# A change to a kernel

A Trainium2 kernel in raw Bass. Each change is traced through the code before it is run; then its result is given, and at the end why.

## The inputs

From the reference program:

~~~python
kernel_name = 'mk_recurrent_d1_jaxref_r8_1e2448'
~~~

The reference program's inputs, by name, type and shape:

~~~text
L0_attn_hidden_states: float32 [2, 512, 512]
L0_attn_in_proj_w: float32 [18560, 512]
L0_attn_conv_w: float32 [10240, 1, 4]
L0_attn_conv_b: float32 [10240]
L0_attn_dt_bias: float32 [128]
L0_attn_D: float32 [128]
L0_attn_norm_w: float32 [8192]
L0_attn_out_proj_w: float32 [512, 8192]
L0_ffn_w1: int32 [5504, 64]
L0_ffn_s1: float32 [11008]
L0_ffn_w2: int32 [5504, 64]
L0_ffn_s2: float32 [11008]
L0_ffn_w3: int32 [5504, 64]
L0_ffn_s3: float32 [11008]
~~~

## The kernel

This version passes the check below. Parts that the changes do not touch are left out, as marked.

~~~python
from contextlib import ExitStack
import concourse.bass as bass
from concourse import mybir
ALU = mybir.AluOpType
ACT = mybir.ActivationFunctionType
F32 = mybir.dt.float32
R32 = mybir.dt.float32r
I32 = mybir.dt.int32
P = 128
SEQS, SEQ, DIM = 2, 512, 512
KT = DIM // P
HEADS, HD = 128, 64
GROUPS, CHUNK = 8, 128
INTER = HEADS * HD
GCH = INTER // GROUPS
HALF = GCH // 2
GH = HEADS // GROUPS
NC = SEQ // CHUNK
TT = SEQS * SEQ // P
CONVS = GCH // P + 2
TILES = GCH // P
BODIES = SEQS * GROUPS
NQ = 4
Q_DT, Q_DEC, Q_CS, Q_CD = range(NQ)
EPS = 1e-5
DT_MIN, DT_MAX = 0.001, 100.0
# ... lines 27 to 32 stand in the diff
    def __init__(self, n, seq, group):
        self.n, self.seq, self.group = n, seq, group
    def plus(self, d):
        m = self.seq + d
        if m == self.seq:
            return self
        return Body(self.n + d, m % SEQS, self.group + m // SEQS if m // SEQS else self.group)
    def exists(self):
        return not isinstance(self.n, int) or 0 <= self.n < BODIES
    def is_number(self, n):
        return isinstance(self.n, int) and self.n == n
def at(body, k, d):
    k += d
    return body.plus(k // TILES), k % TILES
def wait(eng, sem, count):
    if isinstance(count, int) and count <= 0:
        return
    eng.wait_ge(sem, count)
FILL, DRAIN = Body(-1, 1, -1), Body(BODIES, 0, GROUPS)
def over_bodies(eng, step, ahead=None, begin=None, drain=None):
    for n in range(BODIES):
        for k in range(TILES):
# ... lines 55 to 63 left out
def group_exists(group):
    return not isinstance(group, int) or 0 <= group < GROUPS
# ... lines 66 to 79 left out
    for i, (a_hi, a_lo, b_hi, b_lo) in enumerate(terms):
        pe.matmul(dst, a_hi, b_hi, start=(i == 0), stop=False)
        pe.matmul(dst, a_hi, b_lo, start=False, stop=False)
        mm = pe.matmul(dst, a_lo, b_hi, start=False, stop=(i == len(terms) - 1))
    return mm
def by_head(ap):
    return ap.rearrange("p (c j d) -> p c j d", j=2, d=HD)
def per_token(hp, q, k, chunks):
    return (hp[:, q, k, :].rearrange("p (j c) -> p c j", j=2)[:, 0:chunks, :].unsqueeze(3)
            .broadcast_to((P, chunks, 2, HD)))
def build(nc, x, w_conv, w_gate, w_out, w_dt, conv_p, norm_p, head_p, consts, w1q, w1s, w3q, w3s,
          w2q, w2s, shifts, out):
    x_t = x.rearrange("b (t p) d -> (b t) p d", p=P)
    out_t = out.rearrange("b (t p) d -> (b t) p d", p=P)
    cs_d = nc.dram_tensor("cs_d", (SEQS, HEADS, SEQ), F32).ap()
    e_d = nc.dram_tensor("e_d", (SEQS, HEADS, SEQ), F32).ap()
    hp_d = nc.dram_tensor("hp_d", (SEQS, P, NQ, GROUPS, TILES, 2 * NC), F32).ap()
    mamba_d = nc.dram_tensor("mamba_d", (TT, P, DIM), F32).ap()
    with ExitStack() as ctx:
        def sem(name):
            return ctx.enter_context(nc.semaphore(name))
        def alloc(stack, name, shape, dt=F32):
# ... lines 102 to 107 stand in the diff
        conv_hi = [alloc(main, f"conv_hi{i}", [KT, P], R32) for i in range(3)]
        conv_lo = [alloc(main, f"conv_lo{i}", [KT, P], R32) for i in range(3)]
        raw_x = alloc(main, "raw_x", [2, DIM])
        raw_b = alloc(main, "raw_b", [DIM])
        raw_g = alloc(main, "raw_g", [DIM])
        raw_o = alloc(main, "raw_o", [DIM])
        z = alloc(main, "z", [3, SEQ])
        b_t = alloc(main, "b_t", [SEQ])
        cw_all = alloc(main, "cw_all", [GROUPS, CONVS, 5])
        gate_hi = [alloc(main, f"gate_hi{h}", [KT, HALF], R32) for h in range(2)]
        gate_lo = [alloc(main, f"gate_lo{h}", [KT, HALF], R32) for h in range(2)]
        c_t = alloc(main, "c_t", [2, SEQ])
        nw_all = alloc(main, "nw_all", [GROUPS, TILES])
        dc_all = alloc(main, "dc_all", [GROUPS, TILES])
        xt = alloc(main, "xt", [4, SEQ])
        gm = alloc(main, "gm", [NC, CHUNK])
        b_tok = alloc(main, "b_tok", [NC, P])
        gate = alloc(main, "gate", [4, SEQ])
        lm = [alloc(main, f"lm{i}", [2 * NC, CHUNK]) for i in range(3)]
        hp = [alloc(main, f"hp{h}", [NQ, TILES, 2 * NC]) for h in range(2)]
        rstd = alloc(main, "rstd", [NC])
        rstd_sum = alloc(main, "rstd_sum", [NC])
# ... lines 130 to 132 left out
        x_in = alloc(pre, "x_in", [TT, DIM])
        stage = alloc(pre, "stage", [NQ, GROUPS, TILES, 2 * NC])
        wdt_raw = alloc(pre, "wdt_raw", [KT, P])
        wdt_hi = alloc(pre, "wdt_hi", [KT, P], R32)
# ... lines 137 to 139 left out
        wdt_lo = alloc(pre, "wdt_lo", [KT, P], R32)
        heads = alloc(pre, "heads", [3])
        d_row = alloc(pre, "d_row", [P])
        pick = alloc(pre, "pick", [2, P // 2])
        bn = alloc(pre, "bn", [TT, 6])
        mv = alloc(pre, "mv", [TT, 2])
        ln_r = alloc(pre, "ln_r", [TT])
        ones = alloc(pre, "ones", [CHUNK])
        pre.close()
        wout_hi, wout_lo = [], []
        for h in range(2):
            wout_hi.append(alloc(main, f"wout_hi{h}", [4, DIM], R32))
            wout_lo.append(alloc(main, f"wout_lo{h}", [4, DIM], R32))
            if h == 0:
                acc = alloc(main, "acc", [TT, DIM])
        sq = alloc(main, "sq", [SEQ])
        sq_sum = alloc(main, "sq_sum", [SEQ])
        y_hi = alloc(main, "y_hi", [2, SEQ], R32)
        y_lo = alloc(main, "y_lo", [2, SEQ], R32)
        yt = alloc(main, "yt", [2, SEQ])
        ec = [alloc(main, f"ec{i}", [(NC - 1) * CHUNK]) for i in range(2)]
        xdt = alloc(main, "xdt", [NC * P])
# ... lines 162 to 171 stand in the diff
        w2_lo = alloc(ctx, "w2_lo", [MT + 1, DIM], R32)
        h_hi = alloc(ctx, "h_hi", [MT + 1, SEQS * SEQ], R32)
        h_lo = alloc(ctx, "h_lo", [MT + 1, SEQS * SEQ], R32)
        fa = alloc(ctx, "fa", [2, DIM])
        fh = alloc(ctx, "fh", [2, DIM])
        bank = [ctx.enter_context(nc.psum_tensor(f"bank{i}", [P, 512], F32)) for i in range(8)]
        ps_a, ps_g, ps_x, ps_y = bank[0:4]
        ps_o = bank[4:8]
        qt_bank = bank[4:8]
        x_in_s = [sem(f"x_in_s{i}") for i in range(TT)]
        ident_in = sem("ident_in")
        small_in = sem("small_in")
        wdt_in = sem("wdt_in")
        bn_done = sem("bn_done")
        lnr_done = sem("lnr_done")
        xn_done = sem("xn_done")
        xnt_done = sem("xnt_done")
        xnhi_done = sem("xnhi_done")
        xnlo_done = sem("xnlo_done")
        wdt_s = sem("wdt_s")
        wdtlo_s = sem("wdtlo_s")
        dtp_done = sem("dtp_done")
        pick_done = sem("pick_done")
        dmm_done = sem("dmm_done")
        dc_done = sem("dc_done")
        pa = sem("pa")
        pd = sem("pd")
        qt_tr = sem("qt_tr")
        qt_ev = sem("qt_ev")
        cs_out = [sem(f"cs_out{b}") for b in range(SEQS)]
# ... lines 202 to 211 left out
        ec_in = [sem(f"ec_in{i}") for i in range(2)]
        whi_x, whi_b, whi_g, whi_o = sem("whi_x"), sem("whi_b"), sem("whi_g"), sem("whi_o")
        ws_o = sem("ws_o")
        wlo_x, wlo_b, wlo_g, wlo_o = sem("wlo_x"), sem("wlo_b"), sem("wlo_g"), sem("wlo_o")
        xp_done, bp_done = sem("xp_done"), sem("bp_done")
        tap0_x, tap0_b = sem("tap0_x"), sem("tap0_b")
        taps_x, taps_b = sem("taps_x"), sem("taps_b")
        xs_done, bs_done = sem("xs_done"), sem("bs_done")
        gate_done = sem("gate_done")
        gev_done = sem("gev_done")
        gs_done = sem("gs_done")
        gm_mm, gm_done = sem("gm_mm"), sem("gm_done")
        bt_mm, bt_done = sem("bt_mm"), sem("bt_done")
        ss_mm, rs_done, rv_done = sem("ss_mm"), sem("rs_done"), sem("rv_done")
        tx_done = sem("tx_done")
        xdt_done, xw_done = sem("xdt_done"), sem("xw_done")
        min_done, exp_done, sc_done = sem("min_done"), sem("exp_done"), sem("sc_done")
        yd_done, yo_done = sem("yd_done"), sem("yo_done")
        st_mm, st0_done, st1_done, st_done = sem("st_mm"), sem("st0_done"), sem("st1_done"), sem("st_done")
        y1_done, t0_done, add_done, yg_done = sem("y1_done"), sem("t0_done"), sem("add_done"), sem("yg_done")
        hi_done, lo_done, sq_done, sqa_done = sem("hi_done"), sem("lo_done"), sem("sq_done"), sem("sqa_done")
        o_done = sem("o_done")
# ... lines 234 to 240 stand in the diff
        fhi_done = [sem(f"fhi_done{i}") for i in range(3)]
        flo_done = [sem(f"flo_done{i}") for i in range(3)]
        up_done = sem("up_done")
        fs_done = sem("fs_done")
        fm_done = sem("fm_done")
        hhi_done = sem("hhi_done")
        hlo_done = sem("hlo_done")
        dn_done = sem("dn_done")
        g_done = sem("g_done")
        r1_done = sem("r1_done")
        r2_done = sem("r2_done")
        s_in = [sem(f"s_in{i}") for i in range(2)]
        o_out = [sem(f"o_out{i}") for i in range(2)]
        def sums(body):
            return ps_x if body.is_number(BODIES - 1) else ps_g
        block = ctx.enter_context(nc.Block())
        N_SOFT = 3
        N_EXPS = NC + 1
        N_CUM = 4 + NC
        def z_bc(body, i):
            return xt[:, 3, :] if body.n == 0 and i == 1 else z[:, 2, :]
        def wait_hp(eng, body):
# ... lines 263 to 266 left out
        def store_out(sp, t):
            sp.wait_ge(r2_done, t + 1)
            sp.dma_start(out_t[t], fh[:, t % 2, :]).then_inc(o_out[t % 2], 16)
        @block.sync
        def _(sp):
            for t in range(NC):
                sp.dma_start(x_in[:, t, :], x_t[t]).then_inc(x_in_s[t], 16)
# ... lines 274 to 319 left out
                    sp.dma_start(mamba_d[0:NC].rearrange("t p d -> p t d"), acc[:, 0:NC, :]).then_inc(mamba_out, 16)
            def load_x(kx):
                wait(sp, wlo_x, kx - 1)
                sp.dma_start(raw_x[:, kx % 2, :], w_conv[0, X_POS[kx]]).then_inc(rawx_in[kx % 2], 16)
            def load_gate(pos):
                wait(sp, wlo_g, pos)
                sp.dma_start(raw_g[:, :], w_gate[0, pos]).then_inc(rawg_in, 16)
            sp.dma_start(raw_b[:, :], w_conv[0, BC_POS[0]]).then_inc(rawb_in, 16)
            load_x(0)
            load_gate(0)
            for t in range(NC, TT):
                sp.dma_start(x_in[:, t, :], x_t[t]).then_inc(x_in_s[t], 16)
            load_x(1)
            sp.wait_ge(wlo_b, 1)
            sp.dma_start(raw_b[:, :], w_conv[0, BC_POS[1]]).then_inc(rawb_in, 16)
            load_gate(1)
            load_gate(2)
            load_x(2)
            load_rows(FILL, 5)
            load_gate(3)
            load_x(3)
            load_rows(FILL, 6)
# ... lines 342 to 370 stand in the diff
            for t in range(TT):
                if t == 0:
                    sp.wait_ge(hlo_done, 2 * (MT + 1))
                    sp.wait_ge(mamba_out, 16 * SEQS)
# ... lines 375 to 381 stand in the diff
            for k in range(2):
                sp.wait_ge(o_out[k], 16 * TT // 2)
        @block.tensor
        def _(pe):
            def fp32_chunks(dst, lhs, rhs, chunks):
                for c in chunks:
                    mm = pe.matmul(dst[:, c * P:(c + 1) * P], lhs(c), rhs(c), start=True, stop=True)
                return mm
            def project_bc(bd, i):
                pe.wait_ge(wlo_b, 2 * bd.n + i + 1)
                t = slice(bd.seq * SEQ, (bd.seq + 1) * SEQ)
                split_mm(pe, ps_g[:, :], [
                    (conv_hi[2][:, q, :], conv_lo[2][:, q, :], xn_hi[:, q, t], xn_lo[:, q, t])
                    for q in range(KT)]).then_inc(bp_done, 1)
            def y_off(body, k):
                n = TILES * body.n + k
                pv, kp = at(body, k, -1)
                if pv.exists():
                    pe.wait_ge(st_done, n)
                    pe.wait_ge(y1_done, n)
                    fp32_chunks(ps_y, lambda c: state[:, c - 1, :], lambda c: c_t[:, pv.seq, c * P:(c + 1) * P],
                                range(1, NC)).then_inc(yo_done, 1)
            def conv(body, k):
                bd, kx = at(body, k, 3)
                if bd.exists():
# ... lines 407 to 410 left out
                    split_mm(pe, ps_a[:, :], [
                        (conv_hi[kx % 2][:, q, :], conv_lo[kx % 2][:, q, :], xn_hi[:, q, t], xn_lo[:, q, t])
                        for q in range(KT)]).then_inc(xp_done, 1)
# ... lines 414 to 430 left out
            def gate_mm(body, k):
                nx = body.plus(1)
                bd, kg = at(body, k, 2)
                if bd.exists():
# ... lines 435 to 449 left out
                    split_mm(pe, ps_g[:, :], [
                        (gate_hi[kg // 4][:, q, o], gate_lo[kg // 4][:, q, o], xn_hi[:, q, t], xn_lo[:, q, t])
                        for q in range(KT)]).then_inc(gate_done, 1)
# ... lines 453 to 535 left out
            def turn(t):
                pe.wait_ge(xn_done, t + 1)
                wait(pe, xnlo_done, t - 3)
                for k in range(KT):
                    mm = pe.transpose(bank[4 + t % 4][:, k * P:(k + 1) * P], x_in[:, t, k * P:(k + 1) * P], ident[:, :])
                mm.then_inc(xnt_done, 1)
            def steps_dt(b, dst):
                pe.wait_ge(xnhi_done, NC * (b + 1))
                pe.wait_ge(xnlo_done, NC * (b + 1))
                split_mm(pe, dst[:, :], [
                    (wdt_hi[:, k, :], wdt_lo[:, k, :], xn_hi[:, k, b * SEQ:(b + 1) * SEQ],
                     xn_lo[:, k, b * SEQ:(b + 1) * SEQ]) for k in range(KT)]).then_inc(dtp_done, 1)
# ... lines 548 to 579 left out
            def up(m, k, rows, b, i, last=1):
                t = slice(b * SEQ, (b + 1) * SEQ)
                pe.wait_ge(flo_done[i], m + 1)
                wait(pe, fm_done, 2 * m - 2 + b)
                mm = split_mm(pe, bank[4 * k + 2 * b + i][0:rows, :], [
                    (up_hi[i][k][:, kk, 0:rows], up_lo[i][k][:, kk, 0:rows], xn_hi[:, kk, t], xn_lo[:, kk, t])
                    for kk in range(KT)])
# ... lines 587 to 597 left out
            def tile(m, k, rows):
                for b in range(SEQS):
                    for i in range(2):
                        up(m, k, rows, b, i)
            over_tiles(pe, tile)
            rows = [P] * MT + [MREST]
            for t in range(TT):
                if t == 0:
                    pe.wait_ge(hlo_done, 2 * MT)
                    pe.wait_ge(flo_done[2], MT)
                wait(pe, g_done, t - 3)
                for m, r in enumerate(rows):
                    if t == 0 and m == MT:
                        pe.wait_ge(hlo_done, 2 * (MT + 1))
                        pe.wait_ge(flo_done[2], MT + 1)
                    o = slice(t * P, (t + 1) * P)
                    for i, (a, b) in enumerate(((h_hi, w2_hi), (h_hi, w2_lo), (h_lo, w2_hi))):
                        mm = pe.matmul(bank[4 + t % 4][:, :], a[0:r, m, o], b[0:r, m, :],
                                       start=(m == 0 and i == 0), stop=(m == MT and i == 2))
                mm.then_inc(dn_done, 1)
        @block.scalar
        def _(act):
            def round_x(body, k):
                bd, kx = at(body, k, 4)
                if bd.exists():
# ... lines 623 to 625 left out
                    act.activation(conv_hi[kx % 2][:, :, :], raw_x[:, kx % 2, :].rearrange("p (k j) -> p k j", k=KT),
                                   ACT.Copy).then_inc(whi_x, 1)
# ... lines 628 to 637 left out
            def round_bc(body, k):
                for bd, i in bc_piece(body, k):
                    act.wait_ge(rawb_in, 16 * (2 * bd.n + i + 1))
                    wait(act, bp_done, 2 * bd.n + i)
                    act.activation(conv_hi[2][:, :, :], raw_b[:, :].rearrange("p (k j) -> p k j", k=KT),
                                   ACT.Copy).then_inc(whi_b, 1)
            def round_gate(body, k):
                for group, pos in gate_piece(body, k):
                    act.wait_ge(rawg_in, 16 * (8 * group + pos + 1))
                    wait(act, gate_done, 2 * TILES * (group - 1) + TILES + (4 if pos < 4 else 8))
                    act.activation(gate_hi[pos // 4][:, pos % 4, :], raw_g[:, :], ACT.Copy).then_inc(whi_g, 1)
            def round_out(body, k):
                for group, pos in out_piece(body, k):
# ... lines 651 to 660 left out
                    act.activation(raw_o[:, :], raw_o[:, :], ACT.Copy, scale=nw_all[:, group, pos:pos + 1]
                                   ).then_inc(ws_o, 1)
                    act.wait_ge(ws_o, TILES * group + pos + 1)
                    act.activation(wout_hi[pos // 4][:, pos % 4, :], raw_o[:, :], ACT.Copy).then_inc(whi_o, 1)
# ... lines 665 to 690 left out
            def gate_raw(body, k):
                bd, kg = at(body, k, 2)
                if bd.exists():
# ... lines 694 to 696 left out
                    act.activation(gate[:, kg % 4, :], ps_g[:, :], ACT.Copy).then_inc(gev_done, 1)
# ... lines 698 to 729 left out
            def work_b(body, k):
# ... lines 731 to 735 left out
                if pv.exists():
                    act.wait_ge(yg_done, n)
                    wait(act, o_done, n - 2)
                    act.activation(y_hi[:, kp % 2, :], yt[:, kp % 2, :], ACT.Copy).then_inc(hi_done, 1)
# ... lines 740 to 758 left out
            def round_xn(b):
                for t in range(NC * b, NC * b + NC):
                    act.wait_ge(xnt_done, t + 1)
                    act.activation(xn_hi[:, :, t * P:(t + 1) * P],
                                   bank[4 + t % 4][:, :].rearrange("p (k j) -> p k j", k=KT), ACT.Copy
# ... lines 764 to 788 left out
            def first_hp():
                for q in range(NQ):
                    act.wait_ge(qt_tr, q + 1)
                    act.activation(hp[0][:, q, :, :].rearrange("p k (j c) -> p c k j", c=NC),
                                   qt_bank[q][:, :].rearrange("p (c g k j) -> p g c k j", c=NC, g=GROUPS, j=2)[:, 0],
                                   ACT.Copy, scale=-1.0 if q == Q_CS else 1.0).then_inc(hp0_ev, 1)
# ... lines 795 to 801 left out
            act.activation(wdt_hi[:, :, :], wdt_raw[:, :, :], ACT.Copy).then_inc(wdt_s, 1)
# ... lines 803 to 816 left out
            silu_x(Body(0, 0, 0), 0)
            silu_bc(Body(0, 0, 0), 0)
            silu_bc(Body(0, 0, 0), 1)
            gate_raw(FILL, 6)
            silu_x(Body(0, 0, 0), 1)
            work_a(FILL, 7)
            raw_x_conv(FILL, 7)
            round_x(FILL, 7)
            soft_exp(1, ps_y)
            gate_raw(FILL, 7)
            soft_ln(1)
            def begin(k):
                if k == 1:
                    decays(1)
            def send_hp(k):
                for b in range(SEQS):
                    if k == b + 1:
                        act.wait_ge(qt_ev, NQ * (b + 1))
                        act.dma_start(hp_d[b], stage[:, :, :, :, :]).then_inc(hp_out, 16)
            def step(body, k):
                work_a(body, k)
                weights(body, k)
# ... lines 839 to 867 stand in the diff
                    wait(act, fm_done, 2 * m + b - 1)
                    act.activation(fa[0:rows, b, :], bank[4 * k + 2 * b][0:rows, :], ACT.Silu).then_inc(fs_done, 1)
            def hidden(m, k, rows):
                for b in range(SEQS):
                    act.wait_ge(fm_done, 2 * m + b + 1)
                    act.activation(h_hi[0:rows, m, b * SEQ:(b + 1) * SEQ], fh[0:rows, b, :],
                                   ACT.Copy).then_inc(hhi_done, 1)
            staggered(act, unpack, hidden, silus_up)
            for t in range(TT):
                act.wait_ge(dn_done, t + 1)
                if t == 0:
                    act.wait_ge(hlo_done, 2 * (MT + 1))
                wait(act, o_out[t % 2], 16 * (t // 2))
                act.activation(fh[:, t % 2, :], bank[4 + t % 4][:, :], ACT.Silu).then_inc(g_done, 1)
        @block.vector
        def _(dve):
            def taps(bd, pos, dst, src, ready, done, i):
                dve.wait_ge(ready, i + 1)
                for d in range(1, 4):
                    if d > 1:
                        dve.wait_ge(done, 3 * i + d - 1)
                    dve.scalar_tensor_tensor(dst[:, d:SEQ], src[:, 0:SEQ - d], cw_all[:, bd.group, pos, 3 - d:4 - d],
                                             dst[:, d:SEQ], ALU.mult, ALU.add).then_inc(done, 1)
            def mask_gm(body, k):
                n = TILES * body.n + k
                nx = body.plus(1)
                if k == 7 and nx.exists():
                    dve.wait_ge(gm_mm, nx.n + 1)
                    wait(dve, sc_done, n + 1)
                    dve.tensor_tensor(gm[:, :, :], ps_g[:, :].rearrange("p (c l) -> p c l", c=NC),
                                      mask[:, :].unsqueeze(1).broadcast_to((P, NC, CHUNK)), ALU.mult
                                      ).then_inc(gm_done, 1)
            def smallest(body, k):
                bd, kr = at(body, k, 2)
                if bd.exists():
# ... lines 903 to 906 left out
                    dve.scalar_tensor_tensor(lm[m % 3][:, :, :],
                                             hp[bd.seq][:, Q_CS, kr, :].unsqueeze(2).broadcast_to((P, 2 * NC, CHUNK)),
                                             -1.0, lm[m % 3][:, :, :], ALU.mult, ALU.min).then_inc(min_done, 1)
            def scores(body, k):
                bd, k1 = at(body, k, 1)
                if bd.exists():
# ... lines 913 to 917 left out
                    dve.scalar_tensor_tensor(lm_c, lm_c, 1.0, gm[:, :, :].rearrange("p c l -> p (c l)").unsqueeze(1)
                                             .broadcast_to((P, 2, SEQ)), ALU.mult, ALU.mult).then_inc(sc_done, 1)
            def step(body, k):
# ... lines 921 to 924 left out
                if k == 1 and before.exists():
                    dve.wait_ge(ss_mm, before.n + 1)
                    wait(dve, rv_done, before.n)
                    dve.tensor_scalar(rstd_sum[:, :], sums(before)[:, 0:NC], EPS, None, ALU.add).then_inc(rs_done, 1)
                if body.exists():
# ... lines 930 to 933 left out
                    dve.tensor_tensor(by_head(xdt[:, :]), by_head(ps_x[:, :]),
                                      per_token(hp[body.seq], Q_DT, k, NC), ALU.mult).then_inc(xdt_done, 1)
                    wait(dve, st_mm, n)
                    dve.tensor_tensor(by_head(xw[:, :]), by_head(ps_x[:, 0:(NC - 1) * P]),
                                      per_token(hp[body.seq], Q_DEC, k, NC - 1), ALU.mult).then_inc(xw_done, 1)
                if pv.exists():
                    dve.wait_ge(yo_done, n)
                    dve.wait_ge(ec_in[kp % 2], 32 * (TILES // 2 * pv.n + kp // 2 + 1))
                    dve.tensor_tensor(ec[kp % 2][:, :], ps_y[:, P:NC * P], ec[kp % 2][:, :], ALU.mult
# ... lines 943 to 953 left out
                if k == 2 and before.exists():
# ... lines 955 to 958 left out
                    for c in range(NC):
                        t = NC * before.seq + c
                        dve.scalar_tensor_tensor(acc[:, t, :], ps_o[c][:, :], rstd[:, c:c + 1], acc[:, t, :],
                                                 ALU.mult, ALU.add).then_inc(acc_done, 1)
# ... lines 963 to 966 left out
                if body.exists():
# ... lines 968 to 970 left out
                    dve.scalar_tensor_tensor(yt[:, k % 2, :], xt[:, k % 4, :], dc_all[:, body.group, k:k + 1], ps_y[:, :],
                                             ALU.mult, ALU.add).then_inc(y1_done, 1)
                if body.exists():
# ... lines 974 to 976 left out
                    for c in range(1, NC - 1):
                        dve.wait_ge((st0_done, st1_done)[c - 1], n + 1 if c == 1 else 2 * n + 2)
                        for j in range(2):
                            o = slice(HD * j, HD * j + HD)
                            ins = dve.scalar_tensor_tensor(
                                state[:, c, o], state[:, c - 1, o], hp[body.seq][:, Q_CD, k, NC * j + c:NC * j + c + 1],
                                ps_x[:, c * P + HD * j:c * P + HD * j + HD], ALU.mult, ALU.add)
# ... lines 984 to 1000 left out
            def norm(b):
                dve.wait_ge(lnr_done, 2 * b + 2)
                for t in range(NC * b, NC * b + NC):
                    dve.tensor_scalar(x_in[:, t, :], x_in[:, t, :], mv[:, t, 0:1], ln_r[:, t:t + 1], ALU.subtract,
                                      ALU.mult).then_inc(xn_done, 1)
            def low_xn(b):
                for t in range(NC * b, NC * b + NC):
                    dve.wait_ge(xnhi_done, t + 1)
                    o = slice(t * P, (t + 1) * P)
                    dve.tensor_tensor(xn_lo[:, :, o], bank[4 + t % 4][:, :].rearrange("p (k j) -> p k j", k=KT),
                                      xn_hi[:, :, o].bitcast(F32), ALU.subtract).then_inc(xnlo_done, 1)
            def relu_dt(b, src):
                dve.wait_ge(pa, (N_SOFT + N_EXPS) * b + 1)
                dve.tensor_scalar(qt[Q_DT][:, half[b], :].rearrange("p c l -> p (c l)"), src[:, :],
                                  heads[:, 0:1], 0.0, ALU.add, ALU.max).then_inc(pd, 1)
            def cumulate(b):
# ... lines 1017 to 1019 left out
                dve.tensor_tensor(qt[Q_DT][:, half[b], :], qt[Q_DT][:, half[b], :], ecs[:, half[b], :],
                                  ALU.add).then_inc(pd, 1)
# ... lines 1022 to 1025 left out
                dve.tensor_scalar(qt[Q_CD][:, half[b], :], qt[Q_DT][:, half[b], :], heads[:, 2:3], None,
                                  ALU.mult).then_inc(pd, 1)
                dve.wait_ge(pd, n_pd + 3)
                for c in range(NC * b, NC * b + NC):
                    dve.tensor_tensor_scan(qt[Q_CS][:, c, :], ones[:, :], qt[Q_CD][:, c, :], 0.0, ALU.mult,
                                           ALU.add).then_inc(pd, 1)
            def weigh(b):
                dve.wait_ge(pa, (N_SOFT + N_EXPS) * (b + 1))
                dve.wait_ge(pd, (N_CUM + 2) * b + N_CUM)
                dve.tensor_tensor(qt[Q_DEC][:, half[b], :], qt[Q_DEC][:, half[b], :], qt[Q_DT][:, half[b], :],
                                  ALU.mult).then_inc(pd, 1)
                dve.tensor_copy(qt[Q_CD][:, half[b], :],
                                ecs[:, half[b], CHUNK - 1:CHUNK].broadcast_to((P, NC, CHUNK))).then_inc(pd, 1)
            def stage_hp(b):
                if b:
                    dve.wait_ge(hp_out, 16 * b)
                for q in range(NQ):
# ... lines 1043 to 1047 left out
                    if q == Q_CS:
                        dve.tensor_scalar(dst, src, -1.0, None, ALU.mult).then_inc(qt_ev, 1)
# ... lines 1050 to 1070 left out
            cumulate(0)
            taps(first, BC_POS[0], z_bc(first, 0), ps_g, tap0_b, taps_b, 0)
            taps(first, X_POS[0], z[:, 0, :], ps_a, tap0_x, taps_x, 0)
            weigh(0)
            low_xn(1)
            taps(first, BC_POS[1], z_bc(first, 1), ps_g, tap0_b, taps_b, 1)
            dve.wait_ge(dmm_done, 1)
            for j in range(2):
                o = slice(HD * j, HD * j + HD)
                dve.tensor_copy(dc_all[o, :, :], ps_x[o, o].rearrange("p (g k) -> p g k", g=GROUPS)
                                ).then_inc(dc_done, 1)
            dve.wait_ge(dc_done, 2)
            taps(first, X_POS[1], z[:, 1, :], ps_a, tap0_x, taps_x, 1)
            smallest(FILL, 6)
            stage_hp(0)
            mask_gm(FILL, 7)
            scores(FILL, 7)
            smallest(FILL, 7)
            taps(first, X_POS[2], z[:, 0, :], ps_a, tap0_x, taps_x, 2)
            relu_dt(1, ps_y)
            def begin(k):
                if k == 1:
# ... lines 1093 to 1128 stand in the diff
                    wait(dve, hlo_done, 2 * m + b - 1)
                    dve.tensor_tensor(fh[0:rows, b, :], bank[4 * k + 2 * b + 1][0:rows, :], fa[0:rows, b, :],
                                      ALU.mult).then_inc(fm_done, 1)
            staggered(dve, unpack, hidden)
            for t in range(TT):
                dve.wait_ge(g_done, t + 1)
# ... lines 1135 to 1141 stand in the diff
            pool.memset(neg_half[:, :], -0.5).then_inc(init_p, 1)
            pool.memset(one[:, :], 1.0).then_inc(init_p, 1)
            def deviation(b):
                t = slice(NC * b, NC * b + NC)
                pool.wait_ge(bn_done, 2 * NC * (b + 1))
                pool.tensor_scalar(ln_r[:, t], mv[:, t, 1], EPS, None, ALU.add).then_inc(lnr_done, 1)
                if b == 0:
                    pool.wait_ge(init_p, 1)
                pool.wait_ge(lnr_done, 2 * b + 1)
                pool.tensor_tensor(ln_r[:, t], ln_r[:, t], neg_half[:, t], ALU.pow).then_inc(lnr_done, 1)
            def low_x(kx):
                pool.wait_ge(whi_x, kx + 1)
                pool.tensor_tensor(conv_lo[kx % 2][:, :, :], raw_x[:, kx % 2, :].rearrange("p (k j) -> p k j", k=KT),
                                   conv_hi[kx % 2][:, :, :].bitcast(F32), ALU.subtract).then_inc(wlo_x, 1)
            def low_bc(i):
                pool.wait_ge(whi_b, i + 1)
                pool.tensor_tensor(conv_lo[2][:, :, :], raw_b[:, :].rearrange("p (k j) -> p k j", k=KT),
                                   conv_hi[2][:, :, :].bitcast(F32), ALU.subtract).then_inc(wlo_b, 1)
            def split_gate(pos):
                pool.wait_ge(rawg_in, 16 * (pos + 1))
                pool.tensor_copy(gate_hi[pos // 4][:, pos % 4, :], raw_g[:, :]).then_inc(whi_g, 1)
                pool.wait_ge(whi_g, pos + 1)
                pool.tensor_tensor(gate_lo[pos // 4][:, pos % 4, :], raw_g[:, :],
                                   gate_hi[pos // 4][:, pos % 4, :].bitcast(F32), ALU.subtract).then_inc(wlo_g, 1)
            def step(body, k):
# ... lines 1167 to 1173 left out
                if pv.exists():
                    pool.wait_ge(t0_done, n)
                    pool.wait_ge(y1_done, n)
                    pool.tensor_tensor(yt[:, kp % 2, P:SEQ], yt[:, kp % 2, P:SEQ], ec[kp % 2][:, :], ALU.add
# ... lines 1178 to 1180 left out
                    pool.tensor_tensor(yt[:, kp % 2, :], yt[:, kp % 2, :], gate[:, kp % 4, :], ALU.mult
                                       ).then_inc(yg_done, 1)
                bd, kx = at(body, k, 4)
                if bd.exists():
                    pool.wait_ge(whi_x, TILES * bd.n + kx + 1)
                    pool.tensor_tensor(conv_lo[kx % 2][:, :, :],
                                       raw_x[:, kx % 2, :].rearrange("p (k j) -> p k j", k=KT),
                                       conv_hi[kx % 2][:, :, :].bitcast(F32), ALU.subtract).then_inc(wlo_x, 1)
                for bd, i in bc_piece(body, k):
                    pool.wait_ge(whi_b, 2 * bd.n + i + 1)
                    pool.tensor_tensor(conv_lo[2][:, :, :], raw_b[:, :].rearrange("p (k j) -> p k j", k=KT),
# ... lines 1192 to 1200 left out
                if pv.exists() and kp > 0:
                    pool.wait_ge(sq_done, n)
                    wait(pool, sqa_done, (TILES - 1) * pv.n + kp - 1)
                    pool.tensor_tensor(sq_sum[:, :], sq_sum[:, :], sq[:, :], ALU.add).then_inc(sqa_done, 1)
                if pv.exists():
                    pool.wait_ge(hi_done, n)
                    wait(pool, o_done, n - 2)
                    pool.tensor_tensor(y_lo[:, kp % 2, :], yt[:, kp % 2, :], y_hi[:, kp % 2, :].bitcast(F32),
                                       ALU.subtract).then_inc(lo_done, 1)
                if k == 6 and body.is_number(0):
                    pool.wait_ge(hp_out, 16 * SEQS)
                    pool.wait_ge(qt_tr, NQ * SEQS)
                    pool.memset(acc[:, :, :], 0.0).then_inc(zero_done, 1)
            deviation(0)
            low_bc(0)
            low_x(0)
            deviation(1)
            split_gate(0)
            low_x(1)
            low_bc(1)
            split_gate(1)
            split_gate(2)
            split_gate(3)
            low_x(2)
# ... lines 1225 to 1248 stand in the diff
                    t = slice(b * SEQ, (b + 1) * SEQ)
                    pool.wait_ge(hhi_done, 2 * m + b + 1)
# ... lines 1251 to 1256 stand in the diff
    with eng.Fori(1, MT // 2) as i:
        for k in range(2):
            tile(i * 2 + k, k, P)
    tile(MT, MT % 2, MREST)
UP, DOWN = (0, 1), (2,)
def staggered(eng, unpack, hidden, early=None):
    if early:
        early(0, 0, P)
# ... lines 1265 to 1283 stand in the diff
    import concourse.bacc as bacc
    from concourse.bass_utils import run_bass_kernel_spmd as run
    a = {k[3:]: np.asarray(v) for k, v in inputs.items()}
    keep = np.ascontiguousarray
    wt = a["attn_in_proj_w"].T
    g_w = wt[:, 0:INTER]
    x_w = wt[:, INTER:2 * INTER].reshape(DIM, GROUPS, 8, P)
    b_w = wt[:, 2 * INTER:2 * INTER + GROUPS * P].reshape(DIM, GROUPS, 1, P)
    c_w = wt[:, 2 * INTER + GROUPS * P:2 * INTER + 2 * GROUPS * P].reshape(DIM, GROUPS, 1, P)
    def conv_order(x, b, c, axis):
        parts = np.split(x, 8, axis)
        return np.concatenate([parts[0], b, parts[1], c] + parts[2:], axis)
    w_conv = conv_order(x_w, b_w, c_w, 2).reshape(KT, P, GROUPS, CONVS, P).transpose(2, 3, 1, 0, 4)
    w_gate = g_w.reshape(KT, P, GROUPS, 2, HALF).transpose(2, 3, 0, 1, 4)
    w_out = a["attn_out_proj_w"].T.reshape(GROUPS, 8, P, DIM)
    w_dt = wt[:, 2 * INTER + 2 * GROUPS * P:].reshape(KT, P, HEADS).transpose(1, 0, 2)
    cwb = np.concatenate([a["attn_conv_w"][:, 0, :], a["attn_conv_b"][:, None]], 1)
    cx = cwb[0:INTER].reshape(GROUPS, 8, P, 5)
    cb = cwb[INTER:INTER + GROUPS * P].reshape(GROUPS, 1, P, 5)
    cc = cwb[INTER + GROUPS * P:].reshape(GROUPS, 1, P, 5)
    conv_p = conv_order(cx, cb, cc, 1).transpose(2, 0, 1, 3)
    norm_p = a["attn_norm_w"].reshape(GROUPS, 8, P).transpose(2, 0, 1)
# ... lines 1306 to 1308 left out
    def up(w, s):
        q = w.reshape(HIDDEN, KT, 64).transpose(2, 1, 0)
        sc = s.reshape(HIDDEN, KT, 2).transpose(2, 1, 0)
        return (np.broadcast_to(q[None], (2, 64, KT, HIDDEN)).reshape(P, KT, HIDDEN),
                np.broadcast_to(sc[:, None], (2, 64, KT, HIDDEN)).reshape(P, KT, HIDDEN))
    w1q, w1s = up(a["ffn_w1"], a["ffn_s1"])
    w3q, w3s = up(a["ffn_w3"], a["ffn_s3"])
    rows = a["ffn_w2"].shape[0]
    w2q = np.broadcast_to(a["ffn_w2"][:, None], (rows, 2, 64)).reshape(DIM, HIDDEN).T
    w2s = np.broadcast_to(a["ffn_s2"][:, None], (2 * rows, 64)).reshape(DIM, HIDDEN).T
    low = (np.arange(P)[:, None] + HIDDEN * np.arange(DIM)[None, :]) // 64 % 2
    shifts = np.stack([np.where(low, 28, 0), np.where(low, 28, 4)]).astype(np.int32)
    ins = dict(x=a["attn_hidden_states"], w_conv=w_conv.reshape(GROUPS, CONVS, P, DIM),
               w_gate=w_gate.reshape(GROUPS, 8, P, DIM), w_out=w_out, w_dt=w_dt, conv_p=conv_p, norm_p=norm_p,
               head_p=head_p, consts=consts, w1q=w1q, w1s=w1s, w3q=w3q, w3s=w3s, w2q=w2q, w2s=w2s, shifts=shifts)
# ... lines 1324 to 1328 left out
    args["out"] = nc.dram_tensor("out_dram", (SEQS, SEQ, DIM), F32, kind="ExternalOutput").ap()
    build(nc, **args)
    return run(nc, [arrays], core_ids=[0]).results[0]["out_dram"]
~~~

## The check

Each version is built for the chip and then run in the instruction-level simulator with its race detector on. The run must end, and the outputs must be finite and agree with the reference within bounds. A version can fail by a data race, a semaphore race, a deadlock, NaN or inf, wrong values, a read of memory that it has not written, or a refusal by the build. The simulator fills memory that was never written with NaN and refuses most reads of bytes that still belong to an earlier tile.

## Change 1, to the kernel above

~~~diff
--- before.py
+++ after.py
@@ -27,6 +27,8 @@
 HIDDEN = 1376
 MT = HIDDEN // P
 MREST = HIDDEN - MT * P
+SH = 4
+Q_BUFS = (2, 1, 1)
 X_POS = [0, 2, 4, 5, 6, 7, 8, 9]
 BC_POS = [1, 3]
 class Body:
@@ -102,6 +104,7 @@
             return stack.enter_context(nc.sbuf_tensor(name, [P] + shape, dt))
         ident = alloc(ctx, "ident", [P])
         mask = alloc(ctx, "mask", [P])
+        sh = alloc(ctx, "sh", [2, SH], I32)
         xn_hi = alloc(ctx, "xn_hi", [KT, SEQS * SEQ], R32)
         xn_lo = alloc(ctx, "xn_lo", [KT, SEQS * SEQ], R32)
         main = ExitStack()
@@ -162,10 +165,8 @@
         xw = alloc(main, "xw", [(NC - 1) * P])
         state = alloc(main, "state", [NC - 1, P])
         main.close()
-        q_raw = [alloc(ctx, f"q_raw{i}", [DIM], I32) for i in range(3)]
-        q_s = [alloc(ctx, f"q_s{i}", [DIM]) for i in range(3)]
-        shl = alloc(ctx, "shl", [DIM], I32)
-        shr = alloc(ctx, "shr", [DIM], I32)
+        q_raw = [[alloc(ctx, f"q_raw{i}{k}", [DIM], I32) for k in range(Q_BUFS[i])] for i in range(3)]
+        q_s = [[alloc(ctx, f"q_s{i}{k}", [DIM]) for k in range(Q_BUFS[i])] for i in range(3)]
         up_hi = [[alloc(ctx, f"up_hi{i}{k}", [KT, P], R32) for k in range(2)] for i in range(2)]
         up_lo = [[alloc(ctx, f"up_lo{i}{k}", [KT, P], R32) for k in range(2)] for i in range(2)]
         w2_hi = alloc(ctx, "w2_hi", [MT + 1, DIM], R32)
@@ -234,7 +235,7 @@
         zero_done = sem("zero_done")
         acc_done = sem("acc_done")
         mamba_out = sem("mamba_out")
-        q_in = [sem(f"q_in{i}") for i in range(3)]
+        q_in = [[sem(f"q_in{i}{k}") for k in range(Q_BUFS[i])] for i in range(3)]
         sh_in = sem("sh_in")
         nib_done = [sem(f"nib_done{i}") for i in range(3)]
         val_done = [sem(f"val_done{i}") for i in range(3)]
@@ -342,29 +343,30 @@
             load_gate(4)
             load_gate(5)
             step(FILL, 7)
-            def load_up(m, m_rows):
+            def load_up(m, k, m_rows):
                 for i, (wq, ws) in enumerate(((w1q, w1s), (w3q, w3s))):
-                    wait(sp, flo_done[i], m)
-                    v = [t[:, :].rearrange("p (k j) -> p k j", k=KT)[:, :, 0:m_rows] for t in (q_raw[i], q_s[i])]
-                    sp.dma_start(v[0], wq[:, :, bass.ds(m * P, m_rows)]).then_inc(q_in[i], 16)
-                    sp.dma_start(v[1], ws[:, :, bass.ds(m * P, m_rows)]).then_inc(q_in[i], 16)
+                    kb = k % Q_BUFS[i]
+                    wait(sp, flo_done[i], m + 1 - Q_BUFS[i])
+                    v = [up_cols(t, m_rows) for t in (q_raw[i][kb], q_s[i][kb])]
+                    sp.dma_start(v[0], wq[:, :, bass.ds(m * P, m_rows)]).then_inc(q_in[i][kb], 16)
+                    sp.dma_start(v[1], ws[:, :, bass.ds(m * P, m_rows)]).then_inc(q_in[i][kb], 16)
             def load_down(m, m_rows):
                 wait(sp, flo_done[2], m)
-                sp.dma_start(q_raw[2][0:m_rows, :], w2q[bass.ds(m * P, m_rows), :]).then_inc(q_in[2], 16)
-                sp.dma_start(q_s[2][0:m_rows, :], w2s[bass.ds(m * P, m_rows), :]).then_inc(q_in[2], 16)
+                sp.dma_start(q_raw[2][0][0:m_rows, :], w2q[bass.ds(m * P, m_rows), :]).then_inc(q_in[2][0], 16)
+                sp.dma_start(q_s[2][0][0:m_rows, :], w2s[bass.ds(m * P, m_rows), :]).then_inc(q_in[2][0], 16)
             def ahead(s):
                 if s == 4:
                     sp.wait_ge(xp_done, TILES * BODIES)
-                    load_up(0, P)
+                    load_up(0, 0, P)
+                if s == 5:
+                    load_up(1, 1, P)
                     load_down(0, P)
-                    sp.dma_start(shl[:, :], shifts[0]).then_inc(sh_in, 16)
-                    sp.dma_start(shr[:, :], shifts[1]).then_inc(sh_in, 16)
+            sp.dma_start(sh[:, :, :], shifts[:, :, 0:SH].rearrange("s p c -> p s c")).then_inc(sh_in, 16)
             over_bodies(sp, step, ahead)
-            load_up(1, P)
             sp.wait_ge(acc_done, NC * BODIES)
             sp.dma_start(mamba_d[NC:TT].rearrange("t p d -> p t d"), acc[:, NC:TT, :]).then_inc(mamba_out, 16)
             def load_q(m, k, rows):
-                load_up(m, rows)
+                load_up(m, k, rows)
                 load_down(m - 1, P)
             over_tiles(sp, load_q, 2)
             load_down(MT, MREST)
@@ -375,7 +377,7 @@
                 wait(sp, r2_done, t - 1)
                 wait(sp, o_out[t % 2], 16 * (t // 2))
                 sp.dma_start(fa[:, t % 2, :], mamba_d[t]).then_inc(s_in[t % 2], 16)
-                sp.dma_start(q_s[t % 2][:, :], x_t[t]).then_inc(s_in[t % 2], 16)
+                sp.dma_start(q_s[t % 2][0][:, :], x_t[t]).then_inc(s_in[t % 2], 16)
                 if t:
                     store_out(sp, t - 1)
             store_out(sp, TT - 1)
@@ -839,29 +841,29 @@
                 if body.n == 0:
                     send_hp(k)
                 work_b(body, k)
-            def unpack(m, k, rows, parts):
+            def unpack(m, k, h, rows, parts):
                 for i in parts:
                     act.wait_ge(val_done[i], m + 1)
                     if i < 2:
                         wait(act, up_done, 2 * m - 2)
                         act.activation(up_hi[i][k][:, :, 0:rows],
-                                       q_s[i][:, :].rearrange("p (k j) -> p k j", k=KT)[:, :, 0:rows],
+                                       up_cols(q_s[i][k % Q_BUFS[i]], rows),
                                        ACT.Copy).then_inc(fhi_done[i], 1)
                     else:
-                        act.activation(w2_hi[0:rows, m, :], q_s[i][0:rows, :], ACT.Copy).then_inc(fhi_done[i], 1)
+                        act.activation(w2_hi[0:rows, m, :], q_s[i][0][0:rows, :], ACT.Copy).then_inc(fhi_done[i], 1)
             def ahead(s):
                 if s == 5:
                     act.wait_ge(bs_done, 2 * BODIES)
                     act.wait_ge(wlo_g, 8 * GROUPS)
                     act.wait_ge(wlo_o, TILES * GROUPS)
                 if s in (5, 6):
-                    unpack(0, 0, P, UP[s - 5:s - 4])
+                    unpack(0, 0, 0, P, UP[s - 5:s - 4])
             def drain(k):
                 if k == 1:
-                    unpack(1, 1, P, UP)
+                    unpack(1, 1, 0, P, UP)
             over_bodies(act, step, ahead, begin, drain=drain)
             act.wait_ge(acc_done, NC * BODIES)
-            unpack(0, 0, P, DOWN)
+            unpack(0, 0, 0, P, DOWN)
             def silus_up(m, k, rows):
                 for b in range(SEQS):
                     act.wait_ge(up_done, 2 * m + b + 1)
@@ -1093,36 +1095,35 @@
                     cumulate(1)
                 if k == 2:
                     stage_hp(1)
-            def unpack(m, k, rows, parts):
+            def unpack(m, k, h, rows, parts):
                 for i in parts:
-                    dve.wait_ge(q_in[i], 32 * (m + 1))
+                    if isinstance(m, int) and m == 0:
+                        dve.wait_ge(sh_in, 16)
                     if i < 2:
-                        cols = [t[:, :].rearrange("p (k j) -> p k j", k=KT)[:, :, 0:rows] for t in (q_raw[i], q_s[i])]
-                        dve.tensor_scalar(cols[0][0:64], cols[0][0:64], 4, None,
+                        kb = k % Q_BUFS[i]
+                        dve.wait_ge(q_in[i][kb], 32 * (h + 1) if Q_BUFS[i] > 1 else 32 * (m + 1))
+                        q, sc = up_cols(q_raw[i][kb], rows), up_cols(q_s[i][k % Q_BUFS[i]], rows)
+                        dve.tensor_scalar(q, q, sh[:, 0, 0:1], sh[:, 1, 0:1], ALU.logical_shift_left,
                                           ALU.arith_shift_right).then_inc(nib_done[i], 1)
-                        dve.tensor_scalar(cols[0][64:128], cols[0][64:128], 28, 28, ALU.logical_shift_left,
-                                          ALU.arith_shift_right).then_inc(nib_done[i], 1)
+                        dve.wait_ge(nib_done[i], m + 1)
+                        dve.scalar_tensor_tensor(sc, q, 1.0, sc, ALU.mult, ALU.mult).then_inc(val_done[i], 1)
                     else:
-                        cols = [q_raw[i][0:rows, :], q_s[i][0:rows, :]]
-                        if isinstance(m, int) and m == 0:
-                            dve.wait_ge(sh_in, 32)
-                        dve.tensor_tensor(cols[0], cols[0], shl[0:rows, :], ALU.logical_shift_left).then_inc(nib_done[i], 1)
-                        dve.wait_ge(nib_done[i], 2 * m + 1)
-                        dve.tensor_tensor(cols[0], cols[0], shr[0:rows, :], ALU.arith_shift_right).then_inc(nib_done[i], 1)
-                for i in parts:
-                    cols = ([t[:, :].rearrange("p (k j) -> p k j", k=KT)[:, :, 0:rows] for t in (q_raw[i], q_s[i])]
-                            if i < 2 else [q_raw[i][0:rows, :], q_s[i][0:rows, :]])
-                    dve.wait_ge(nib_done[i], 2 * m + 2)
-                    dve.scalar_tensor_tensor(cols[1], cols[0], 1.0, cols[1], ALU.mult, ALU.mult
-                                             ).then_inc(val_done[i], 1)
+                        dve.wait_ge(q_in[i][0], 32 * (m + 1))
+                        for c in range(SH):
+                            q = q_raw[i][0][0:rows, :].rearrange("p (j c) -> p c j", c=SH)[:, c, :]
+                            dve.tensor_scalar(q, q, sh[0:rows, 0, c:c + 1], sh[0:rows, 1, c:c + 1],
+                                              ALU.logical_shift_left, ALU.arith_shift_right).then_inc(nib_done[i], 1)
+                        dve.wait_ge(nib_done[i], SH * m + SH)
+                        dve.scalar_tensor_tensor(q_s[i][0][0:rows, :], q_raw[i][0][0:rows, :], 1.0,
+                                                 q_s[i][0][0:rows, :], ALU.mult, ALU.mult).then_inc(val_done[i], 1)
             def ahead(s):
                 if s in (5, 6):
-                    unpack(0, 0, P, UP[s - 5:s - 4])
+                    unpack(0, 0, 0, P, UP[s - 5:s - 4])
             def drain(k):
                 if k == 1:
-                    unpack(1, 1, P, UP)
+                    unpack(1, 1, 0, P, UP)
             over_bodies(dve, step, ahead, begin, drain=drain)
-            unpack(0, 0, P, DOWN)
+            unpack(0, 0, 0, P, DOWN)
             def hidden(m, k, rows):
                 for b in range(SEQS):
                     dve.wait_ge(fs_done, 2 * m + b + 1)
@@ -1135,7 +1136,7 @@
                 dve.wait_ge(s_in[t % 2], 32 * (t // 2 + 1))
                 dve.tensor_tensor(fh[:, t % 2, :], fh[:, t % 2, :], fa[:, t % 2, :], ALU.mult).then_inc(r1_done, 1)
                 dve.wait_ge(r1_done, t + 1)
-                dve.scalar_tensor_tensor(fh[:, t % 2, :], fh[:, t % 2, :], 1.0, q_s[t % 2][:, :], ALU.mult, ALU.add
+                dve.scalar_tensor_tensor(fh[:, t % 2, :], fh[:, t % 2, :], 1.0, q_s[t % 2][0][:, :], ALU.mult, ALU.add
                                          ).then_inc(r2_done, 1)
         @block.gpsimd
         def _(pool):
@@ -1225,24 +1226,23 @@
             split_gate(4)
             low_x(3)
             split_gate(5)
-            def unpack(m, k, rows, parts):
+            def unpack(m, k, h, rows, parts):
                 for i in parts:
                     pool.wait_ge(fhi_done[i], m + 1)
                     if i < 2:
-                        v = q_s[i][:, :].rearrange("p (k j) -> p k j", k=KT)[:, :, 0:rows]
-                        pool.tensor_tensor(up_lo[i][k][:, :, 0:rows], v, up_hi[i][k][:, :, 0:rows].bitcast(F32),
+                        pool.tensor_tensor(up_lo[i][k][:, :, 0:rows], up_cols(q_s[i][k % Q_BUFS[i]], rows), up_hi[i][k][:, :, 0:rows].bitcast(F32),
                                            ALU.subtract).then_inc(flo_done[i], 1)
                     else:
-                        pool.tensor_tensor(w2_lo[0:rows, m, :], q_s[i][0:rows, :], w2_hi[0:rows, m, :].bitcast(F32),
+                        pool.tensor_tensor(w2_lo[0:rows, m, :], q_s[i][0][0:rows, :], w2_hi[0:rows, m, :].bitcast(F32),
                                            ALU.subtract).then_inc(flo_done[i], 1)
             def ahead(s):
                 if s in (5, 6):
-                    unpack(0, 0, P, UP[s - 5:s - 4])
+                    unpack(0, 0, 0, P, UP[s - 5:s - 4])
             def drain(k):
                 if k == 2:
-                    unpack(1, 1, P, UP)
+                    unpack(1, 1, 0, P, UP)
             over_bodies(pool, step, ahead, drain=drain)
-            unpack(0, 0, P, DOWN)
+            unpack(0, 0, 0, P, DOWN)
             pool.wait_ge(mamba_out, 16 * SEQS)
             def hidden(m, k, rows):
                 for b in range(SEQS):
@@ -1251,6 +1251,8 @@
                     pool.tensor_tensor(h_lo[0:rows, m, t], fh[0:rows, b, :], h_hi[0:rows, m, t].bitcast(F32),
                                        ALU.subtract).then_inc(hlo_done, 1)
             staggered(pool, unpack, hidden)
+def up_cols(t, rows):
+    return t[:, :].rearrange("p (k j) -> p k j", k=KT)[:, :, 0:rows]
 def over_tiles(eng, tile, first=1):
     if first == 1:
         tile(1, 1, P)
@@ -1265,19 +1267,19 @@
     hidden(0, 0, P)
     with eng.Fori(1, MT // 2) as i:
         for k in range(2):
-            unpack(i * 2 + k, k, P, UP)
+            unpack(i * 2 + k, k, i, P, UP)
             if early:
                 early(i * 2 + (k - 1), 1 - k, P)
-            unpack(i * 2 + (k - 1), 1 - k, P, DOWN)
+            unpack(i * 2 + (k - 1), 1 - k, i, P, DOWN)
             hidden(i * 2 + (k - 1), 1 - k, P)
-    unpack(MT, MT % 2, MREST, UP)
+    unpack(MT, MT % 2, MT // 2, MREST, UP)
     if early:
         early(MT - 1, (MT - 1) % 2, P)
-    unpack(MT - 1, (MT - 1) % 2, P, DOWN)
+    unpack(MT - 1, (MT - 1) % 2, 0, P, DOWN)
     hidden(MT - 1, (MT - 1) % 2, P)
     if early:
         early(MT, MT % 2, MREST)
-    unpack(MT, MT % 2, MREST, DOWN)
+    unpack(MT, MT % 2, 0, MREST, DOWN)
     hidden(MT, MT % 2, MREST)
 def kernel(**inputs):
     import numpy as np
~~~

### Trace

1. Hunks in order.
 - Constants `SH = 4`, `Q_BUFS = (2, 1, 1)`.
 - New tile `sh` `[P, 2, 4]` I32 in `ctx`, 32 bytes, ahead of `main`.
 - `q_raw`, `q_s` become lists of buffers; `shl`, `shr` go.
 - `q_in` becomes per buffer: `q_in00`, `q_in01`, `q_in10`, `q_in20`.
 - SP: `load_up(m, k, rows)`, a new `flo_done` bound, `load_up(1, 1)` moved into `ahead(5)` with `load_down(0)`, and one `sh` DMA before `over_bodies`.
 - Final phase: `q_s[t % 2][0]` in SP and DVE.
 - ACT and Pool `unpack`: extra argument `h`, new buffer indices.
 - DVE `unpack`: pointer-scalar shifts, `nib_done` counts of 1 and 4 per tile.
 - `up_cols` helper; `staggered` passes `h`.

2. Space. FFN phase: 8 buffers of 2 KiB replace 6 plus `shl`, `shr`, so 16 KiB both ways. `ident`, `mask` 1 KiB, `xn` 32, q 16, `up` 16, `w2` 44, `h` 88, `fa`/`fh` 8: 205 KiB + 32 B = 209952 against about 212,800. Main phase: 33 + 100 + 32 (`wout`) + 16 (`acc`) + 24 (tail) = 205 KiB, plus `cw_all` 1600, `nw_all`/`dc_all` 512, `rstd` pair 32, `sh` 32: 212096, leaving about 700 bytes. Lines 130 to 132 are left out; they must open `pre` and could hold little more than `neg_half` and `one`. The printed sum fits.

3. Overlay. The q buffers lie on closed `main` tiles, from the same base. In KiB: `conv_hi` 0-6, `conv_lo` 6-12, `raw_x` 12-16. New order: `q_raw00` 0-2, `q_raw01` 2-4, `q_raw10` 4-6, `q_raw20` 6-8, `q_s00` 8-10, `q_s01` 10-12, `q_s10` 12-14, `q_s20` 14-16. Does a DMA land on live weights? All loads follow `sp.wait_ge(xp_done, TILES * BODIES)` = 128. That increment comes from the last conv, behind PE's wait on the Pool's low part, so `conv_*[0..1]` and `raw_x` are dead. `conv_hi[2]`/`conv_lo[2]` are read by `project_bc`; the Trainium skill states that matmuls complete in program order, so these are dead if the last `project_bc` is issued before the last conv. Its call site is left out. The old `q_raw2` and `q_s2` sat on exactly those 4-6 and 10-12 ranges and were loaded after the same wait, so the need is the same set of bytes behind the same wait. `up_hi[0][0]` still begins at 16.

4. `sh` contents. The DMA takes `shifts[:, :, 0:SH].rearrange("s p c -> p s c")`: shape `[128, 2, 4]`, matching `sh`. Is period 4 right? `low = (p + 1376*c) // 64 % 2`; 1376*4 = 5504 = 86*64, and 86 is even, so the column pattern repeats every 4. A tile offset of 128*m adds 2m, even. The view `"p (j c) -> p c j"` with c=4 puts column 4j+c under c. Correct.
 For `UP`, column 0 gives `p // 64`: partitions 0-63 shift left 0 and right 4, partitions 64-127 shift 28 and 28. The removed code shifted right 4 on `[0:64]` and 28/28 on `[64:128]`. Same values.

5. Is the operand legal? `dve.tensor_scalar(q, q, sh[:, 0, 0:1], sh[:, 1, 0:1], ...)` has two `[P,1]` I32 scalars. The Trainium skill's page on DVE scalar operands asks that two pointer scalars share a dtype and says that in raw-bit mode a 4-byte pointer scalar reaches the lane as raw bits. Both are I32, shifts lie in 0..28, below saturation. All operands start at partition 0, so no quadrant mismatch. Whether the builder takes an integer scalar pointer is not shown by any printed line; hardware allows it.

6. `sh_in`: one DMA, +16; `dve.wait_ge(sh_in, 16)` whenever m is int 0. First use is `ahead(5)`, m=0. Later tiles follow on the same queue. Covered.

7. DVE ordering in `UP`: one shift, `nib_done[i]` +1, wait m+1. At m=0: 1; m=10: 11. `DOWN`: four shifts, wait 4m+4: m=0 gives 4, m=10 gives 44. The multiply reads q after the wait. Do the four unsynchronised shifts conflict? Each reads and writes its own residue class of columns, in place, so no byte is shared. `low_xn` likewise writes interleaved slabs back to back. The in-place access is the same pattern in and out, so a two-port mode does not read a location that the other half wrote.

8. `q_in` counts. `q_in00` gets tiles 0, 2, ..., 10: 6 × 32 = 192. DVE waits `32*(h+1)`: m=0 h=0: 32; m=2 i=1: 64; m=6 i=3: 128; m=10 h=`MT // 2`=5: 192. `q_in01`: tiles 1, 3, 5, 7, 9; drain m=1 h=0: 32; m=3 i=1: 64; m=9 i=4: 160. Matches. `q_in10`, `q_in20` use `32*(m+1)` over one buffer, as many loads as tiles. Two loads never share a semaphore in flight: the next load of a buffer waits for `flo_done` of its former tile, which follows the DVE's full wait.

9. Buffer reuse: `wait(sp, flo_done[i], m + 1 - Q_BUFS[i])`. i=0, m=2: 1, so tile 0 is through DVE, ACT and Pool before `q_raw00`/`q_s00` are overwritten; m=3: 2; m=10: 9, tile 8 done. i=1, m=2: 2. For i=0 `kb` is `k % 2` = m % 2 on all of SP, DVE, ACT and Pool. Right.

10. Could SP block for ever in `ahead(5)`? `load_up(1, 1, P)` for i=0 needs nothing (count 0); for i=1 it waits `flo_done[1] >= 1`, met by the Pool's `ahead(6)`. That needs ACT `fhi_done[1]`, DVE `val_done[1]` and `q_in10 >= 32`, which `ahead(4)` issued. But Pool and DVE must first reach slot 6 of the last body, so they must not need something that SP issues later. The candidate is `ec`: DVE at step k waits for `ec_in` of tile k-1. If ahead precedes its step, slot 6 needs tile 4, from SP steps through 4; if it follows, slot 6 needs tile 5, from steps through 5. Either way it holds when SP loads tile t no later than step t. The row loads run three tiles ahead (`load_rows(FILL, 5)` for tile 0), so tile 7 is out by step 4. ACT's slot 5 already waits `wlo_g` 64 and `wlo_o` 64, so gate and output weights are finished rounding. SP's step, lines 274 to 319, and `over_bodies`, lines 55 to 63, are left out; a two-buffer `ec` prefetched before its step satisfies the condition, but it is not proved.

11. After the bodies: SP stores `mamba_d`, then m=2: `flo_done[0] >= 1`, `flo_done[1] >= 2` (from the drain's `unpack(1, ...)`), `load_down(1)` at `flo_done[2] >= 1` from `DOWN` of tile 0, whose load went out in `ahead(5)`. The DVE drain at m=1 needs `q_in01 >= 32` and `q_in10 >= 64`, both issued there. Then `unpack(2, UP)` precedes `unpack(1, DOWN)`, the same order as SP's loads. The tail, `load_down(10)` at `flo_done[2] >= 10`, follows `DOWN` of tile 9. No cycle.

12. Final phase. `x_t` goes to `q_s[0][0]` and `q_s[1][0]` after `hlo_done` 22; those tiles were last read by Pool for tile 10, upstream of `up_done` and hence of that count. DVE reads the same names. Every old use of `shl`, `shr` and flat `q_s` in the printed lines is renamed.

13. Forecast. Values, counts and overlays close. The riskiest new access is the DMA of tile 1 into `q_s01` over `conv_lo[2]`, covered by `sp.wait_ge(xp_done, TILES * BODIES)`. What remains is possible only: SP's earlier block in `ahead(5)`, first, and the builder's treatment of integer scalar pointers, second. A pass is expected.

Verdict before the run: it passes the check (chance of passing: 83 in 100).

### Result

The version passed the check.

## Why change 1 passed

A near version failed with a data race:

~~~text
RaceCondition: Single-core race (core 0)
WRITE(sh) without proper synchronization with prior op READ(xw) which is PE instruction #7420, but this WRITE is only synchronized with PE instructions through #7418. The current op is SDMA packets on HWDGE queue of SP (qSPDynamicHW) engines 0,1,2,3,4,5,6,7,8,9,10,11,12,13,14,15 (#692 on engine 0).
Prior Instruction I-10900 :  PE Matmult out=[dt.float32@bank2_set+128:[[512, 128], [1, 128]]] in=[dt.float32@xw_set+128:[[384, 128], [1, 128]], dt.float32@b_tok_set+128:[[512, 128], [1, 128]]] start_tensor_calc=True stop_tensor_calc=True tile_size=(128, 128) tile_position=(0, 0) 
[cut]
~~~

From that version to this one:

~~~diff
--- before.py
+++ after.py
@@ -105,4 +105,5 @@
         ident = alloc(ctx, "ident", [P])
         mask = alloc(ctx, "mask", [P])
+        sh = alloc(ctx, "sh", [2, SH], I32)
         xn_hi = alloc(ctx, "xn_hi", [KT, SEQS * SEQ], R32)
         xn_lo = alloc(ctx, "xn_lo", [KT, SEQS * SEQ], R32)
@@ -175,5 +176,4 @@
         fa = alloc(ctx, "fa", [2, DIM])
         fh = alloc(ctx, "fh", [2, DIM])
-        sh = alloc(ctx, "sh", [2, SH], I32)
         bank = [ctx.enter_context(nc.psum_tensor(f"bank{i}", [P, 512], F32)) for i in range(8)]
         ps_a, ps_g, ps_x, ps_y = bank[0:4]
@@ -358,9 +358,9 @@
                 if s == 4:
                     sp.wait_ge(xp_done, TILES * BODIES)
-                    sp.dma_start(sh[:, :, :], shifts[:, :, 0:SH].rearrange("s p c -> p s c")).then_inc(sh_in, 16)
                     load_up(0, 0, P)
                 if s == 5:
                     load_up(1, 1, P)
                     load_down(0, P)
+            sp.dma_start(sh[:, :, :], shifts[:, :, 0:SH].rearrange("s p c -> p s c")).then_inc(sh_in, 16)
             over_bodies(sp, step, ahead)
             sp.wait_ge(acc_done, NC * BODIES)
~~~

The fragile place is the home of `sh`. In this version `sh = alloc(ctx, "sh", [2, SH], I32)` stands before `main = ExitStack()`, so its 32 bytes belong to no tile of `main`, and nothing that closes or reopens that space touches them. The single load runs before `over_bodies(sp, step, ahead)`, and the first reader is covered by `dve.wait_ge(sh_in, 16)`.

The near version allocated `sh` after `fh`, behind `main.close()`. By the printed sizes that is byte 209920, while `xw` spans about 208992 to 210528 (lines 130 to 132 are left out). Its load followed `sp.wait_ge(xp_done, TILES * BODIES)`. `conv` works on `at(body, k, 3)`, so that count of 128 comes from step 4 of the last body, and later steps still read `xw`. The message names exactly this pair: WRITE(sh) against READ(xw), PE #7420, with the write synchronized only through #7418.

The deciding rule comes from the code and the message: a DMA into overlaid bytes must be ordered after the last access of the former tile, and the `xp_done` wait proves PE finished only through the conv matmul that brings the count to 128, not the `xw` reads issued after it. The same wait does serve the `q_raw` and `q_s` loads, which lie over `conv_hi`, `conv_lo` and `raw_x`.

On a chip. No chip run of this version is shown, and a pass in the simulator leaves that open.

The trace in hindsight. The forecast was right. Steps 3, 8 and 9 decided it: the overlay of the q buffers, the `q_in` counts (192 and 160) and the `flo_done` bounds all recompute. The sums in step 2, 209952 and 212096, recompute as well. The overlay of `sh` itself was never tested: step 1 records "ahead of `main`", but step 3 examines only the q buffers and step 6 only the read after the load, so the risk that the near version met was not closed. Steps 2, 3 and 10 leaned on left-out lines: 130 to 132, the wait before the last conv and the `project_bc` call site, and the SP step with `over_bodies`. The pass settles, for the simulator, the builder's acceptance of the integer scalar pointers and the possible block in `ahead(5)`.

To carry over. When a small constant tile is added to a kernel that reuses SBUF after a stack is closed, find which earlier tile its bytes overlay and check that the wait before its load covers that tile's last reader. A wait that covers one overlaid region, such as the conv weights, need not cover another.
